# A change to a kernel

A Trainium2 kernel in raw Bass. Each change is traced through the code before it is run; then its result is given, and at the end why.

## The inputs

The reference program's inputs, by name, type and shape:

~~~text
x: float32 [8, 256, 512]
ctx_512: float32 [8, 256, 128]
L0_attn_W_in: float32 [2368, 512]
L0_attn_conv_w: float32 [1280, 4]
L0_attn_dt_bias: float32 [64]
L0_attn_A_log: float32 [64]
L0_attn_D: float32 [64]
L0_attn_norm_w: float32 [1024]
L0_attn_W_out: float32 [512, 1024]
L0_ffn_router_logits: float32 [512, 8]
L0_ffn_gating_einsum: float32 [8, 2, 512, 512]
L0_ffn_linear: float32 [8, 512, 512]
L0_ffn_per_expert_scale: float32 [8]
L0_ffn_router_scale: float32 [512]
~~~

## The kernel

This version passes the check below. Parts that the changes do not touch are left out, as marked.

~~~python
from contextlib import ExitStack
import concourse.bass as bass
import numpy as np
from concourse import mybir
F32 = mybir.dt.float32
BF16 = mybir.dt.bfloat16
F16 = mybir.dt.float16
I32 = mybir.dt.int32
ALU = mybir.AluOpType
ACT = mybir.ActivationFunctionType
AX = mybir.AxisListType
P = 128
NB, L, DIM = 8, 256, 512
TPB = L // P
NT = NB * TPB
KD = DIM // P
HID, NH, HP, NS = 1024, 64, 16, 128
CONV = HID + 2 * NS
NCZ, NCX = HID // P, CONV // P
TAPS = 4
HG = 4
NG = NH // HG
DROWS = 3 * (NG + HG)
QH, KVH, DH = 32, 8, 16
SLOT = 64
NE, EH = 8, 512
MT = (2 * NT * P + NE * (P - 1)) // P
WR = 4
LN_EPS, RMS_EPS, ROUTER_EPS = 1e-5, 1e-5, 1e-6
NPR = QH // 2
PARTS = 3 * DH
NHALF = NG // 2
PER_B = TPB * NG
UNITS = [(b, c, hf) for b in range(NB) for c in range(TPB) for hf in range(2)]
NS_STEPS = len(UNITS) * NHALF
PAIRS = [4, 0, 1, 2, 3]
ITEMS = [(kh, par, t, quad) for kh in range(2) for par in range(2) for t in range(TPB) for quad in range(4)]
ODD = [(quad + par) % 2 for kh, par, t, quad in ITEMS]
LEAD = 5
NORMED = [(0, 2, -44), (2, 4, -13), (4, 16, -11)]
ROUTED = [(3, 0, 8), (6, 8, 14), (7, 14, 16)]
def sweeps():
    left = [[(t, k) for t in range(TPB) for k in range(KVH)] for odd in range(2)]
    order = []
    for p in range(len(ITEMS)):
        odd = 1 - ODD[(p - LEAD) % len(ITEMS)]
        order.append((*left[odd].pop(0), odd))
    return order
SWEEPS = sweeps()
class Steps:
    def __init__(self, e, sem):
        self.e, self.sem, self.n = e, sem, 0
    def settle(self, instruction):
        self.n += 1
        instruction.then_inc(self.sem, 1)
        self.e.wait_ge(self.sem, self.n)
def numbered(order):
    seen, nth = {}, {}
    for piece in order:
        seen[piece[0]] = nth[piece] = seen.get(piece[0], 0) + 1
    return nth
def mixer_slots():
    slots = {}
    def put(s, *pieces):
        slots.setdefault(s, []).extend(pieces)
    for i in range(NS_STEPS + 6):
        for s, stage in ((i - 6, "heads"), (i - 3, "mix"), (i - 2, "exp"), (i - 1, "bound"), (i, "decay")):
            if 0 <= s < NS_STEPS and (stage != "heads" or s % 2):
                put(i, ((stage + ("_v" if s % 2 else "_g")) if stage == "mix" else stage, s))
    for u, (b, c, hf) in enumerate(UNITS):
        v = NHALF * u
        if hf == 0:
            put(v - 1, ("cb", b, c))
            put(v, ("cb_mask", b, c))
        put(v + 2, ("x_turn", b, c, hf))
        put(v + 2.9, ("xdt", b, c, hf))
        put(v + 9, ("dx", b, c, hf))
        f = v + NHALF
        if c == 0:
            put(f + 1, ("state", b, c, hf))
# ... lines 81 to 104 left out
    for b in range(NB):
# ... lines 106 to 113 left out
        put(r + 5, ("dt", b))
        put(r + 7, ("dt_exp", b))
        put(r + 9, ("log1p", b, 0))
        put(r + 10, ("log1p", b, 1))
        put(r + 12, ("cum", b))
        put(r + 14, ("decays", b))
        put(r + 16, ("split", b, 0))
        put(r + 17, ("wdec", b))
        put(r + 18, ("split", b, 1))
        put(r + 20, ("split", b, 2), ("cum_out", b))
        put(r + 22, ("dt_turn", b))
        put(r + 24, ("dt_tok", b))
        for j, at in zip(PAIRS, (13, 17, 20, 24, 29)):
            put(r + at, ("x", b, j, 0))
            put(r + at + 1, ("x", b, j, 1))
            put(r + at + 2, ("x_copy", b, j))
            put(r + at + 3, ("taps", b, j, 0))
            put(r + at + 4, ("taps", b, j, 1))
            put(r + at + 5, ("x_tanh", b, j))
# ... lines 133 to 140 left out
    if stage in ("x", "z"):
# ... lines 142 to 155 left out
def shared_banks(order, size, use):
    at = {piece: n for n, piece in enumerate(order)}
    bank, opened_after, last = {}, {}, [None] * size
    for n, piece in enumerate(order):
        used = use(*piece)
        if used and used[0] not in bank:
            k = min(range(size), key=lambda i: -1 if last[i] is None else at[last[i]])
            if last[k] is not None:
                assert at[last[k]] < n, (piece, last[k])
                opened_after[piece] = last[k]
            bank[used[0]], last[k] = k, used[1]
    return bank, opened_after
def attention_slots():
    slots = {-54: [("freed",)], -len(ITEMS): [("v_init",)], -1: [("mixed",)], 1: [("router_in",)], 16: [("r_init",)]}
    def put(s, *pieces):
        slots.setdefault(s, []).extend(pieces)
# ... lines 172 to 230 left out
    def among(a):
        for at, end, first, width in ((-54, -40, NS_STEPS - 20, 9), (-40, -33, NS_STEPS - 11, 4.9), (-33, -1, NS_STEPS - 3, 19)):
            if at <= a < end:
                return first + width * (a - at) / (end - at)
        return last + 1 + a
# ... lines 236 to 243 left out
def layer_kernel(nc, A, out):
    x_rows = A["x"].rearrange("b s d -> (b s) d").rearrange("(t p) d -> p t d", p=P)
    ctx_rows = A["ctx_512"].rearrange("b s d -> (b s) d").rearrange("(t p) d -> p t d", p=P)
    tokens = nc.dram_tensor("normed_tokens", [(NT + 1) * P, DIM], F32).ap()
    cum_dram = [nc.dram_tensor(f"cum_scratch{i}", [3, NH, TPB, P], BF16).ap() for i in range(2)]
# ... lines 249 to 251 left out
    ORDER, MIXER = whole_order()
    nth = numbered([("a_exp",)] + ORDER)
    with ExitStack() as top:
        semaphore = lambda name: top.enter_context(nc.semaphore(name))
        piece_done = {stage: semaphore(stage) for stage in sorted({piece[0] for piece in nth})}
        def done(*piece):
            return piece_done[piece[0]], nth[piece]
        tensor_step, vector_step, scalar_step, gpsimd_step = (semaphore(f"{n}_step") for n in ("tensor", "vector", "scalar", "gpsimd"))
        load_ident, load_const, load_r, load_m = (semaphore(f"load_{n}") for n in ("ident", "const", "router", "moe"))
        load_x = [semaphore(f"load_x{i}") for i in range(2)]
        load_w = {kind: semaphore(f"load_w_{kind}") for kind in ("dt", "xbc", "z", "out")}
        store_cum, load_cum, load_ctx, load_max = (semaphore(n) for n in ("store_cum", "load_cum", "load_ctx", "load_max"))
        store_tokens = [semaphore(f"store_tokens{i}") for i in range(2)]
        load_e = [semaphore(f"load_e{i}") for i in range(WR)]
        def sb(stack, name, shape, dt=F32):
            return stack.enter_context(nc.sbuf_tensor(name, shape, dt))
        def bank(stack, name):
            return stack.enter_context(nc.psum_tensor(name, [P, 512], F32))
        x_sb = sb(top, "x_sb", [P, NT, DIM])
        ident = sb(top, "ident", [P, P])
        ident16 = sb(top, "ident16", [P, P], F16)
# ... lines 273 to 278 left out
        xbc = [sb(top, "xbc0", [P, NCX, L])]
# ... lines 280 to 284 left out
        with ExitStack() as st:
# ... lines 286 to 294 left out
            conv_w = sb(st, "conv_w", [P, NCX, TAPS])
            norm_w = sb(st, "norm_w", [P, NCZ])
            d_w = sb(st, "d_w", [P, NCZ])
            head_w = sb(st, "head_w", [NH, 4])
            causal = sb(st, "causal", [P, P])
            expand = sb(st, "expand", [NH, NCZ // 2, P])
            ones = sb(st, "ones", [P, 1])
            bn = sb(st, "bn", [P, NT, 6])
            mv = sb(st, "mv", [P, NT, 2])
            rows = sb(st, "rows", [P, 3, NT])
            rstats = sb(st, "rstats", [P, 4])
            xbc.append(sb(st, "xbc1", [P, NCX, L]))
            select_f = xbc[0][:, 0:NCZ, :].rearrange("p c t -> p (c t)")
            head_sign = zs[:, 0:2, :].rearrange("p c t -> p (c t)")
            dtT = sb(st, "dtT", [NH, 6, L])
            wdecT = sb(st, "wdecT", [NH, P])
            cum3 = sb(st, "cum3", [NH, 3, TPB, P], BF16)
            dt_tok = [sb(st, f"dt_tok{i}", [P, TPB, NH]) for i in range(2)]
            wdec_tok = [sb(st, f"wdec_tok{i}", [P, NH]) for i in range(2)]
            ecum = [sb(st, f"ecum{i}", [NH, P]) for i in range(2)]
            LT = sb(st, "LT", [P, TPB, NG, P], BF16)
            RT = sb(st, "RT", [P, TPB, HG * P], BF16)
            b_tok = sb(st, "b_tok", [P, NS])
            cbm = [sb(st, f"cbm{i}", [P, P]) for i in range(2)]
            xdt = [sb(st, f"xdt{i}", [P, NH // 2, 2 * HP]) for i in range(2)]
            state = sb(st, "state", [P, HID])
            decay = [sb(st, f"decay{i}", [P, HG * P]) for i in range(4)]
            mix = [sb(st, f"mix{i}", [P, HG * P]) for i in range(5)]
            eexp = sb(st, "eexp", [P, 512])
            dx = sb(st, "dx", [P, 512])
            squares = sb(st, "squares", [P, 512])
            yz = [sb(st, f"yz{i}", [P, NCZ, P]) for i in range(2)]
        work_bank, work_after = shared_banks(ORDER, 5, bank_use)
        work = lambda *use: work_ps[work_bank[use]]
        work16 = lambda *use: work(*use)[:, :].bitcast(F16)
        score_ps = decay_ps
        heads_of = lambda hf: slice(hf * NH // 2, (hf + 1) * NH // 2)
        mixed = lambda s: ("mix_v" if s % 2 else "mix_g", s)
        logit = sb(top, "logit", [P, NT, NE])
        sel = [sb(top, f"sel{i}", [P, NT, NE]) for i in range(3)]
        weight = sb(top, "weight", [P, NT, NE])
        value = sb(top, "value", [P, 2, 2, NT])
        before = sb(top, "before", [P, P])
# ... lines 338 to 372 left out
        N_ITEMS = len(ITEMS)
        with ExitStack() as st:
# ... lines 375 to 401 left out
            out_init, scatter = semaphore("out_init"), semaphore("scatter")
            gather = [semaphore(f"gather{i}") for i in range(3)]
            counted, owners_known, places_v, places_g, places_used, spread, ids_known, rows_known = (
                semaphore(n) for n in ("counted", "owners_known", "places_v", "places_g", "places_used", "spread", "ids_known", "rows_known"))
            x_turned, turn_copied, gated, gelu_done, upped, act_done, act_turned, downed, y_done = (
                semaphore(n) for n in ("x_turned", "turn_copied", "gated", "gelu_done", "upped", "act_done", "act_turned", "downed", "y_done"))
        turn_of_x = lambda i: 2 * i - 1 if i else 0
        turn_of_act = lambda i: 2 * i + 2 if i < MT - 1 else 2 * MT - 1
        PLACED = [(c, t) for c in range(2) for t in range(NT)]
        by_gpsimd = [n for n, (c, t) in enumerate(PLACED) if t % 3 == 2]
        by_vector = [n for n, (c, t) in enumerate(PLACED) if t % 3 != 2]
        def root_guess(e, own, v, y, tmp):
            own.settle(e.tensor_scalar(tmp.bitcast(I32), v.bitcast(I32), 1, None, ALU.arith_shift_right))
            return e.tensor_scalar(y.bitcast(I32), tmp.bitcast(I32), -1.0, float(0x5F3759DF), ALU.mult, ALU.add)
        def root_newton(e, own, v, y, tmp):
            for i in range(3):
                own.settle(e.tensor_tensor(tmp, y, y, ALU.mult))
                own.settle(e.tensor_tensor(tmp, tmp, v, ALU.mult))
                own.settle(e.tensor_scalar(tmp, tmp, -0.5, 1.5, ALU.mult, ALU.add))
                m = e.tensor_tensor(y, y, tmp, ALU.mult)
                if i < 2:
                    own.settle(m)
            return m
        def variance_guess(e, own, mv, rows, ts):
            own.settle(e.tensor_scalar(rows[:, 0, ts], mv[:, ts, 1], LN_EPS, None, ALU.add))
            return root_guess(e, own, rows[:, 0, ts], rows[:, 1, ts], rows[:, 2, ts])
        def channels(e, ps, at, b, col, width):
            for k in range(KD):
                m = e.matmul(ps[0:width, at:at + L], w_in[:, k, col:col + width], xnT[b % 2][:, k, :], start=(k == 0), stop=(k == KD - 1))
            return m
        def turned(e, ps, source, n=4):
            for k in range(n):
                m = e.transpose(ps[:, k * P:(k + 1) * P], source(k), (ident16 if ps.dtype == F16 else ident)[:, :])
            return m
        def tensor_mixer(e, piece):
# ... lines 437 to 448 left out
            elif stage in ("x", "z"):
                b, j, half = key
                if b == 0 and half == 0:
                    e.wait_ge(load_w["xbc" if stage == "x" else "z"], 16)
                col = (HID if stage == "x" else 0) + (2 * j + half) * P
                channels(e, work(stage, b, j), half * L, b, col, P).then_inc(piece_done[stage], 1)
            elif stage == "dt_turn":
                b, = key
# ... lines 457 to 461 left out
            elif stage == "cb":
# ... lines 463 to 465 left out
                if c == 0:
                    e.transpose(ps[:, P:2 * P], bc[:, NCZ, 0:P], ident[:, :])
                e.matmul(ps[:, 0:P], bc[:, NCZ, tok], bc[:, NCZ + 1, tok], start=True, stop=True).then_inc(piece_done[stage], 1)
            elif stage == "x_turn":
                b, c, hf = key
# ... lines 471 to 473 left out
            elif stage == "state":
                b, c, hf = key
                e.wait_ge(*done("xdt", b, c, hf))
                e.matmul(work(*piece)[:, :], b_tok[:, :], xw[:, heads_of(hf), :].rearrange("p h w -> p (h w)"), start=True, stop=True).then_inc(piece_done[stage], 1)
            elif stage == "expand":
                b, c, hf = key
# ... lines 480 to 489 left out
            elif stage == "ones":
                e.wait_ge(*done("fold", *key))
                e.matmul(work(*piece)[:, 0:1], squares[:, 0:P], ones[:, 0:1], start=True, stop=True).then_inc(piece_done[stage], 1)
            elif stage == "out":
                tile, part = key
                if part == 0:
                    e.wait_ge(*done("yz", tile // TPB, tile % TPB, 1))
                    if tile == 0:
                        e.wait_ge(*done("scale_out"))
                for ct in (2 * part, 2 * part + 1):
                    m = e.matmul(work(stage, tile)[:, :], yz[tile % 2][:, ct, :], w_out[:, ct, :], start=(ct == 0), stop=(ct == NCZ - 1))
                m.then_inc(piece_done[stage], 1)
            elif stage == "decay":
                s, = key
                b, c, hf = UNITS[s // NHALF]
                if s % PER_B == 0:
                    e.wait_ge(load_cum, 16 * 8 * (b + 1))
                if s >= 3:
                    e.wait_ge(*done("bound", s - 3))
                rows = slice(64 * (b % 2), 64 * (b % 2) + DROWS)
                e.matmul(decay_ps[s % 3][:, :], LT[rows, c, hf * NHALF + s % NHALF, :], RT[rows, c, :], start=True, stop=True).then_inc(piece_done[stage], 1)
            elif stage == "heads":
                s, = key
                u, ct = s // NHALF, s % NHALF // 2
                b, c, hf = UNITS[u]
                if ct == 0:
                    e.wait_ge(*done("xdt", b, c, hf))
                e.wait_ge(*done("mix_g", s - 1))
                e.wait_ge(*done("mix_v", s))
                for odd in range(2):
# ... lines 520 to 524 left out
        def scalar_mixer(e, own, piece):
            stage, *key = piece
            if stage == "xn_copy":
                b, t = key
                e.wait_ge(*done("xn_turn", b, t))
                if b >= 2 and t == 0:
                    e.wait_ge(*done("z", b - 2, 3, 1))
                ps = work("xn_turn", b, t)
                e.activation(xnT[b % 2][:, :, t * P:(t + 1) * P], ps[:, :].rearrange("p (k j) -> p k j", k=KD), ACT.Copy).then_inc(piece_done[stage], 1)
            elif stage == "constants":
                e.wait_ge(load_const, 16 * 11)
                e.activation(head_w[:, 2:3], head_w[:, 1:2], ACT.Exp).then_inc(piece_done["a_exp"], 1)
            elif stage == "dt_exp":
                b, = key
                e.wait_ge(*done("dt", b))
                if b:
                    e.wait_ge(*done("dt_turn", b - 1))
                    e.wait_ge(*done("split", b - 1, 2))
                own.settle(e.activation(dtT[:, 0, :], work("dt", b)[0:NH, 0:L], ACT.Identity, bias=head_w[:, 0:1]))
                own.settle(e.activation(dtT[:, 1, :], dtT[:, 0, :], ACT.Abs))
                own.settle(e.activation(dtT[:, 2, :], dtT[:, 1, :], ACT.Exp, scale=-1.0))
                e.activation(dtT[:, 3, :], dtT[:, 2, :], ACT.Ln, bias=1.0).then_inc(piece_done[stage], 1)
            elif stage == "decays":
# ... lines 548 to 553 left out
                e.activation(wdecT[:, :], dtT[:, 0, 0:P], ACT.Exp, bias=dtT[:, 0, P - 1:P], scale=-1.0)
                e.activation(ecum[b % 2][:, :], dtT[:, 0, P:2 * P], ACT.Exp).then_inc(piece_done[stage], 1)
            elif stage == "dt_tok":
                b, = key
# ... lines 558 to 576 left out
            elif stage == "x_tanh":
                b, j = key
                e.wait_ge(*done("taps", b, j, 1))
                if b >= 2:
                    e.wait_ge(*done("carry", b - 2, 1, 1))
                    e.wait_ge(*done("yz", b - 2, 1, 1))
                e.activation(xbc[b % 2][:, 2 * j:2 * j + 2, :], conv[(5 * b + PAIRS.index(j)) % 2][:, :, :], ACT.Tanh).then_inc(piece_done[stage], 1)
            elif stage == "z_tanh":
                b, j = key
# ... lines 586 to 588 left out
                ps = work("z", b, j)
                e.activation(zs[:, 2 * j:2 * j + 2, :], ps[:, :].rearrange("p (c t) -> p c t", c=2), ACT.Tanh, scale=0.5).then_inc(piece_done[stage], 1)
            elif stage == "state_copy":
                b, c, hf = key
# ... lines 593 to 603 left out
                b, c, hf = key
                u = UNITS.index(tuple(key))
                e.wait_ge(*done("yz", *key))
                if u:
                    e.wait_ge(*done("ones", *UNITS[u - 1]))
                e.activation(squares[:, :].rearrange("p (c j) -> p c j", j=P), yz[(b * TPB + c) % 2][:, 4 * hf:4 * hf + 4, :], ACT.Square).then_inc(piece_done[stage], 1)
            elif stage == "bound":
                s, = key
                e.wait_ge(*done("decay", s))
                if s >= 4:
                    e.wait_ge(*done(*mixed(s - 4)))
                e.activation(decay[s % 4][:, :], decay_ps[s % 3][:, :], ACT.Relu, scale=-1.0).then_inc(piece_done[stage], 1)
            elif stage == "exp":
                s, = key
                e.wait_ge(*done("bound", s))
                e.activation(decay[s % 4][:, :], decay[s % 4][:, :], ACT.Exp, scale=-1.0).then_inc(piece_done[stage], 1)
        def mixing(e, s, c):
            cb = cbm[c][:, :].rearrange("p (o i) -> p o i", o=1).to_broadcast([P, HG, P])
            four = lambda a: a[:, :].rearrange("p (h i) -> p h i", h=HG)
            return e.tensor_tensor(four(mix[s % 5]), four(decay[s % 4]), cb, ALU.mult)
        def vector_mixer(e, own, piece):
            stage, *key = piece
            if stage == "bn":
                tile, = key
                if tile in (0, TPB):
                    e.wait_ge(load_x[tile // TPB], 16)
                e.bn_stats(bn[:, tile, :], x_sb[:, tile, :]).then_inc(piece_done[stage], 1)
            elif stage == "stats":
                first, end, _ = NORMED[key[0]]
# ... lines 633 to 635 left out
                own.settle(m)
                variance_guess(e, own, mv, rows, slice(first, end)).then_inc(piece_done[stage], 1)
            elif stage == "xn":
                b, t = key
                tile = b * TPB + t
                e.wait_ge(*done("newton", min(b, 2)))
                if b or t:
                    e.wait_ge(*done("xn_turn", b - 1 + t, 1 - t))
                e.tensor_scalar(xn[:, :], x_sb[:, tile, :], mv[:, tile, 0:1], rows[:, 1, tile:tile + 1], ALU.subtract, ALU.mult).then_inc(piece_done[stage], 1)
            elif stage == "constants":
                e.wait_ge(load_const, 16 * 11)
                e.memset(ones[:, :], 1.0)
                for i in range(2):
                    e.memset(raw[i][:, :, 0:TAPS - 1], 0.0)
                    e.memset(xdt[i][:, :, :], 0.0)
                e.wait_ge(load_ident, 16)
                e.tensor_copy(ident16[:, :], ident[:, :])
                for c in range(TPB):
                    e.tensor_copy(LT[:, c, :, :], select_f.rearrange("p (g j) -> p g j", j=P))
                    e.tensor_copy(RT[:, c, :], head_sign)
                e.tensor_scalar(conv_w[:, :, :], conv_w[:, :, :], 0.5, None, ALU.mult)
                e.wait_ge(*done("a_exp"))
# ... lines 658 to 679 left out
            elif stage == "split":
# ... lines 681 to 683 left out
                if i == 0:
                    e.wait_ge(*done("cum", b))
                    if b:
                        e.wait_ge(store_cum, 16 * b)
                else:
                    e.wait_ge(*done("split", b, i - 1))
                if i < 2:
                    own.settle(e.tensor_copy(part, src))
# ... lines 692 to 719 left out
            elif stage == "cb_mask":
                b, c = key
                e.wait_ge(*done("cb", b, c))
                if b:
                    e.wait_ge(*done("mix_g", PER_B * (b - 1) + NG * (c + 1) - 2))
                if c == 0:
                    if b:
                        e.wait_ge(*done("state", b - 1, 0, 1))
                    e.tensor_copy(b_tok[:, :], work("cb", b, c)[:, P:2 * P])
                e.tensor_tensor(cbm[c][:, :], work("cb", b, c)[:, 0:P], causal[:, :], ALU.mult).then_inc(piece_done[stage], 1)
            elif stage == "xdt":
                b, c, hf = key
# ... lines 732 to 734 left out
                if u >= 2:
                    e.wait_ge(*done("heads", NHALF * (u - 1) - 1))
                if c == 0:
                    if b:
# ... lines 739 to 751 left out
            elif stage == "yz":
                b, c, hf = key
                u = UNITS.index(tuple(key))
                tile, tok, cts = b * TPB + c, slice(c * P, (c + 1) * P), slice(4 * hf, 4 * hf + 4)
                e.wait_ge(*done("heads", NHALF * u + NHALF - 1))
                four = lambda a: a[:, :].rearrange("p (c j) -> p c j", j=P)
                y = yz[tile % 2][:, cts, :]
# ... lines 759 to 781 left out
            elif stage == "mix_v":
                s, = key
                b, c, hf = UNITS[s // NHALF]
                e.wait_ge(*done("exp", s))
                if s >= 5:
                    e.wait_ge(*done("heads", s - 4))
                if s % NHALF == 1:
                    e.wait_ge(*done("cb_mask", b, c))
                mixing(e, s, c).then_inc(piece_done[stage], 1)
        def gpsimd_mixer(e, own, piece):
            stage, *key = piece
            if stage == "newton":
                first, end, _ = NORMED[key[0]]
                e.wait_ge(*done("stats", *key))
                root_newton(e, own, rows[:, 0, first:end], rows[:, 1, first:end], rows[:, 2, first:end]).then_inc(piece_done[stage], 1)
            elif stage == "scale_out":
                e.wait_ge(load_const, 16 * 11)
                e.wait_ge(load_w["out"], 16)
                for c in range(NCZ):
                    m = e.tensor_scalar(w_out[:, c, :], w_out[:, c, :], norm_w[:, c:c + 1], 0.5, ALU.mult, ALU.mult)
                m.then_inc(piece_done[stage], 1)
            elif stage == "mix_g":
                s, = key
                b, c, hf = UNITS[s // NHALF]
                e.wait_ge(*done("exp", s))
                if s >= 5:
                    e.wait_ge(*done("heads", s - 5))
                if s % NHALF == 0:
                    e.wait_ge(*done("cb_mask", b, c))
                mixing(e, s, c).then_inc(piece_done[stage], 1)
# ... lines 812 to 831 left out
        def sync_constants(e):
            e.dma_start(x_sb[:, 0:TPB, :], x_rows[:, 0:TPB, :]).then_inc(load_x[0], 16)
            e.dma_start(conv_w[:, :, :], A["L0_attn_conv_w"].rearrange("(c p) k -> p c k", p=P)).then_inc(load_const, 16)
            e.dma_start(norm_w[:, :], A["c_norm_w"]).then_inc(load_const, 16)
            e.dma_start(d_w[:, :], A["c_D_channels"]).then_inc(load_const, 16)
            e.dma_start(head_w[:, 0:1], A["L0_attn_dt_bias"].rearrange("(h o) -> h o", o=1)).then_inc(load_const, 16)
            e.dma_start(head_w[:, 1:2], A["L0_attn_A_log"].rearrange("(h o) -> h o", o=1)).then_inc(load_const, 16)
            e.dma_start(causal[:, :], A["c_causal"]).then_inc(load_const, 16)
            e.dma_start(expand[:, :, :], A["c_expand"].rearrange("h (c p) -> h c p", p=P)).then_inc(load_const, 16)
            for i in range(2):
                e.dma_start(select_f[64 * i:64 * (i + 1), :], A["c_select"]).then_inc(load_const, 16)
                e.dma_start(head_sign[64 * i:64 * (i + 1), :], A["c_head_sign"]).then_inc(load_const, 16)
            e.wait_ge(load_w["xbc"], 16)
            e.dma_start(w_in[:, :, 0:HID], w_rows[:, :, 0:HID]).then_inc(load_w["z"], 16)
            e.dma_start(w_out[:, :, :], A["c_w_outT"].rearrange("(c p) d -> p c d", p=P)).then_inc(load_w["out"], 16)
            e.dma_start(x_sb[:, TPB:NT, :], x_rows[:, TPB:NT, :]).then_inc(load_x[1], 16)
            e.wait_ge(*done("constants"))
        def sync_mixer(e, piece):
            stage, *key = piece
            if stage == "cum_out":
                b, = key
                e.wait_ge(*done("split", b, 2))
                if b >= 2:
                    e.wait_ge(*done("decay", PER_B * (b - 1) - 1))
                rows, base = cum_dram[b % 2], 64 * (b % 2)
                e.dma_start(rows.rearrange("s h c j -> h s c j"), cum3[:, :, :, :]).then_inc(store_cum, 16)
                e.wait_ge(store_cum, 16 * (b + 1))
                for c in range(TPB):
                    e.dma_start(RT[base:base + 3 * NG, c, :].rearrange("p (h i) -> p h i", h=HG),
                                rows.rearrange("s (g h) c i -> (s g) c h i", h=HG)[:, c, :, :]).then_inc(load_cum, 16)
                    for s in range(3):
                        e.dma_start(LT[base + 3 * NG + HG * s:base + 3 * NG + HG * (s + 1), c, :, :],
                                    rows.rearrange("s (g h) c j -> s c h g j", h=HG)[s, c, :, :, :]).then_inc(load_cum, 16)
        def tensor_attention(e, piece):
            stage, *key = piece
            if stage == "mixed":
                e.wait_ge(*done("x_add", NT - 1))
            elif stage == "k_turn":
                b, t = key
                e.wait_ge(*done("k_lo", b, t))
                m = turned(e, work16(*piece), lambda k: k_st[t][:, k, :, :].rearrange("p a s -> p (a s)"), KVH)
                m.then_inc(piece_done[stage], 1)
            elif stage == "q_turn":
                b, t, half = key
                e.wait_ge(*done("q_lo", b, t))
                e.wait_ge(*done("q_dup", b, t))
# ... lines 878 to 897 left out
            elif stage == "score":
# ... lines 899 to 901 left out
                if s % N_ITEMS == 0:
                    e.wait_ge(load_max, 32 * (b + 1))
                e.wait_ge(*(done("exponent", s - 3) if s >= 3 else done("bound", NS_STEPS - 1)))
                e.matmul(score_ps[s % 3][:, :], kT[b % 3][base:base + PARTS + 1, k, t * P:(t + 1) * P],
                         qT[b % 3][base:base + PARTS + 1, 2 * k:2 * k + 2, :], start=True, stop=True).then_inc(piece_done[stage], 1)
            elif stage == "product":
                s, = key
# ... lines 909 to 932 left out
        def scalar_attention(e, piece):
# ... lines 934 to 936 left out
            elif stage == "freed":
                e.wait_ge(*done("z", NB - 1, NCZ // 2 - 1, 1))
                e.wait_ge(*done("x_gate", NB - 1, PAIRS[-1]))
            elif stage == "mixed":
                e.wait_ge(*done("x_add", NT - 1))
            elif stage == "k_hi":
                b, t = key
                both = ctx[b % 3][:, t, :, :].rearrange("p k (o d) -> p k o d", o=1).to_broadcast([P, KVH, 2, DH])
                e.wait_ge(load_ctx, 16 * (b + 1))
                if b:
                    e.wait_ge(*done("k_turn", b - 1, t))
                e.activation(k_st[t][:, :, :, 0:DH], both, ACT.Copy)
                e.activation(k_st[t][:, :, :, 2 * DH:3 * DH], both, ACT.Copy).then_inc(piece_done[stage], 1)
            elif stage == "q":
# ... lines 951 to 955 left out
                else:
                    e.wait_ge(*done("xn_turn", NB - 1, 1))
                e.activation(a_xn[t][:, :], x_sb[:, tile, :], ACT.Identity, bias=a_rows[:, 3, tile:tile + 1], scale=a_rows[:, 1, tile:tile + 1]).then_inc(piece_done[stage], 1)
            elif stage == "q_hi":
                b, t = key
# ... lines 961 to 964 left out
            elif stage == "q_copy_s":
                b, t, half = key
                e.wait_ge(*done("q_turn", b, t, half))
                if b >= 3 and t == 0:
                    e.wait_ge(*done("score", N_ITEMS * (b - 2) - 1))
                e.activation(qT[b % 3][:, NPR // 2:NPR, t * P:(t + 1) * P], work16("q_turn", b, t, half).rearrange("p (k j) -> p k j", j=P), ACT.Copy).then_inc(piece_done[stage], 1)
            elif stage == "exponent":
                s, = key
                e.wait_ge(*done("score", s))
                if s >= 12 and s % 4 == 0:
                    e.wait_ge(*done("product", s - 9))
                e.activation(prob[s % 12][:, :], score_ps[s % 3][:, :], ACT.Exp, scale=DH ** -0.5).then_inc(piece_done[stage], 1)
            elif stage == "pv_copy":
                b, g = key
# ... lines 979 to 983 left out
            elif stage == "r_xn":
# ... lines 985 to 987 left out
                if b:
                    e.wait_ge(*done("r_turn", b - 1, t))
                    e.wait_ge(store_tokens[t], 16 * b)
                e.activation(r_xn[t][:, :], x_sb[:, tile, :], ACT.Identity, bias=r_rows[:, 3, tile:tile + 1], scale=r_rows[:, 1, tile:tile + 1]).then_inc(piece_done[stage], 1)
            elif stage == "r_copy":
                b, t = key
# ... lines 994 to 997 left out
            elif stage == "c_exp":
                g, = key
                _, first, end = ROUTED[g]
                e.wait_ge(*done("c_logit", g))
                e.activation(weight[:, first:end, :], weight[:, first:end, :], ACT.Exp).then_inc(piece_done[stage], 1)
        def vector_attention(e, own, piece):
            stage, *key = piece
            if stage == "freed":
                e.wait_ge(*done("z", NB - 1, NCZ // 2 - 1, 1))
                e.wait_ge(*done("x_gate", NB - 1, PAIRS[-1]))
            elif stage == "a_init":
                i, = key
                if i == 0:
                    e.wait_ge(*done("z", NB - 2, NCZ // 2 - 1, 1))
                else:
                    e.wait_ge(*done("carry", NB - 2, 1, 1))
# ... lines 1014 to 1051 left out
            elif stage == "q_copy_v":
                b, t, half = key
                e.wait_ge(*done("q_turn", b, t, half))
                e.tensor_copy(qT[b % 3][:, 0:NPR // 2, t * P:(t + 1) * P], work16("q_turn", b, t, half).rearrange("p (k j) -> p k j", j=P)).then_inc(piece_done[stage], 1)
            elif stage == "max_fold":
                b, p = key
# ... lines 1058 to 1067 left out
            elif stage == "n_copy":
                b, = key
                e.wait_ge(*done("n_turn", b))
                if b >= 2:
                    e.wait_ge(load_max, 32 * (b - 1))
                e.tensor_copy(nmaxT[b % 2][:, :], work16("n_turn", b)[0:QH, 0:L]).then_inc(piece_done[stage], 1)
            elif stage == "pv_out":
# ... lines 1075 to 1088 left out
            elif stage == "r_stats":
# ... lines 1090 to 1096 left out
                own.settle(m)
                variance_guess(e, own, r_mv, r_rows, slice(b * TPB, (b + 1) * TPB)).then_inc(piece_done[stage], 1)
            elif stage == "r_keep":
                b, t = key
# ... lines 1101 to 1137 left out
            elif stage == "c_weight":
# ... lines 1139 to 1154 left out
                m.then_inc(piece_done[stage], 1)
        def row_newton(e, own, mv, rows, ts):
            own.settle(root_newton(e, own, rows[:, 0, ts], rows[:, 1, ts], rows[:, 2, ts]))
            own.settle(e.tensor_tensor(rows[:, 3, ts], mv[:, ts, 0], rows[:, 1, ts], ALU.mult))
            return e.tensor_scalar(rows[:, 3, ts], rows[:, 3, ts], -1.0, None, ALU.mult)
        def gpsimd_attention(e, own, piece):
# ... lines 1161 to 1165 left out
            elif stage == "q_newton":
                j, = key
                e.wait_ge(*done("q_stats", j))
                row_newton(e, own, a_mv, a_rows, slice(2 * TPB * j, 2 * TPB * (j + 1))).then_inc(piece_done[stage], 1)
            elif stage == "k_lo":
                b, t = key
# ... lines 1172 to 1178 left out
            elif stage == "v_in":
                b, t = key
                e.wait_ge(load_ctx, 16 * (b + 1))
                e.wait_ge(*done("v_init"))
                if b >= 2 and t == 0:
# ... lines 1184 to 1195 left out
            elif stage == "r_newton":
                b, = key
                e.wait_ge(*done("r_stats", b))
                row_newton(e, own, r_mv, r_rows, slice(b * TPB, (b + 1) * TPB)).then_inc(piece_done[stage], 1)
            elif stage == "c_newton":
                g, = key
# ... lines 1202 to 1204 left out
        def sync_attention(e, piece):
# ... lines 1206 to 1215 left out
            elif stage == "ctx_in":
                b, = key
                if b >= 3:
                    e.wait_ge(*done("v_in", b - 3, 1))
                    e.wait_ge(*done("k_lo", b - 3, 1))
                e.dma_start(ctx[b % 3][:, :, :, :].rearrange("p t k d -> p t (k d)"), ctx_rows[:, b * TPB:(b + 1) * TPB, :]).then_inc(load_ctx, 16)
                e.wait_ge(load_ctx, 16 * (b + 1))
            elif stage == "first_expert":
                e.dma_start(row_id[:, :], A["c_row_id"]).then_inc(load_m, 16)
# ... lines 1225 to 1228 left out
            elif stage == "n_out":
                b, = key
                e.wait_ge(*done("n_copy", b))
                for odd in range(2):
                    row = SLOT * odd + PARTS
                    e.dma_start(qT[b % 3][row:row + 1, :, :], nmaxT[b % 2][odd * NPR:(odd + 1) * NPR, :]).then_inc(load_max, 16)
                e.wait_ge(load_max, 32 * (b + 1))
            elif stage == "r_store":
                b, t = key
# ... lines 1238 to 1242 left out
        def tensor_experts(e):
# ... lines 1244 to 1247 left out
            e.matmul(up_ps[0][:, 0:NT * NE], m_ones[:, :], both, start=True, stop=True)
            e.matmul(gate_ps[0][:, 0:NT * NE], before[:, :], both, start=True, stop=True).then_inc(counted, 1)
            for n, (c, t) in enumerate(PLACED):
                if t == 0:
# ... lines 1252 to 1260 left out
            def turn_x(i):
                n = turn_of_x(i)
                e.wait_ge(gather[i % 3], 16 * (i // 3 + 1))
                if n >= 2:
                    e.wait_ge(turn_copied, n - 1)
                turned(e, mturn_ps[n % 2], lambda k: xg[i % 3][:, k * P:(k + 1) * P]).then_inc(x_turned, 1)
            def down(i):
                e.wait_ge(turn_copied, turn_of_act(i) + 1)
                if i >= 2:
                    e.wait_ge(y_done, i - 1)
                for k in range(KD):
                    m = e.matmul(down_ps[i % 2][:, :], actT[i % 2][:, k, :], w_e[:, bass.ds(place[i], 1), k, 2 * EH:].rearrange("p o n -> p (o n)"), start=(k == 0), stop=(k == KD - 1))
                m.then_inc(downed, 1)
# ... lines 1274 to 1295 left out
            def copy_x(i):
                e.wait_ge(x_turned, i + 1)
                if i >= 2:
                    e.wait_ge(upped, i - 1)
                e.activation(xgT[i % 2][:, :, :], mturn_ps[turn_of_x(i) % 2][:, :].rearrange("p (k j) -> p k j", k=KD), ACT.Copy).then_inc(turn_copied, 1)
# ... lines 1301 to 1312 left out
        def place_rows(e, n):
            c, t = PLACED[n]
            if n >= 12:
                e.wait_ge(places_used, n - 11)
            return e.tensor_scalar(places[n % 12][:, :], row_id[:, :], place_of[:, c, t:t + 1], None, ALU.is_equal)
# ... lines 1318 to 1371 left out
            def weigh(i):
                e.wait_ge(downed, i + 1)
                if i >= 3:
                    e.wait_ge(scatter, 16 * (i - 2))
                e.tensor_scalar(y_out[i % 3][:, :], down_ps[i % 2][:, :], row_w[:, i:i + 1], None, ALU.mult).then_inc(y_done, 1)
# ... lines 1377 to 1394 left out
            def fetch(i):
                if i >= 3:
                    e.wait_ge(x_turned, i - 2)
                e.indirect_dma_start(out=xg[i % 3][:, :], out_offset=None, in_=tokens,
                                     in_offset=bass.IndirectOffsetOnAxis(ap=ids[:, i:i + 1], axis=0)).then_inc(gather[i % 3], 16)
            def put_back(i):
                e.wait_ge(y_done, i + 1)
                e.wait_ge(*((scatter, 16 * i) if i else (out_init, 16 * (NT + 1))))
                e.indirect_dma_start(out=out, out_offset=bass.IndirectOffsetOnAxis(ap=ids[:, i:i + 1], axis=0),
                                     in_=y_out[i % 3][:, :], in_offset=None, compute_op=ALU.add).then_inc(scatter, 16)
# ... lines 1405 to 1412 left out
        def sync_experts(e):
            for t in range(NT):
                if t % TPB == 0:
                    e.wait_ge(*done("attend", t // TPB))
                e.dma_start(out[t * P:(t + 1) * P, :], x_sb[:, t, :]).then_inc(out_init, 16)
            e.dma_start(out[NT * P:(NT + 1) * P, :], x_sb[:, 0, :]).then_inc(out_init, 16)
            e.wait_ge(owners_known, 1)
            for i in range(1, MT):
                if i >= WR:
                    e.wait_ge(downed, i - WR + 1)
                expert = e.value_load(owner[0:1, 0, i:i + 1], min_val=0, max_val=NE - 1)
                at = e.value_load(owner[0:1, 1, i:i + 1], min_val=0, max_val=WR - 1)
                new = e.value_load(owner[0:1, 2, i:i + 1], min_val=0, max_val=1)
                e.dma_start(w_e[:, bass.ds(at, 1), :, :], expert_dram[:, bass.ds(expert, 1), :, :], cond=new).then_inc(load_e[i % WR], 16)
            e.wait_ge(out_init, 16 * (NT + 1))
            e.wait_ge(scatter, 16 * MT)
        with nc.Block() as block:
            @block.tensor
            def _(e):
                e.wait_ge(load_ident, 16)
                for piece in ORDER:
                    if piece in work_after:
                        e.wait_ge(*done(*work_after[piece]))
                    if piece[0] in MIXER:
                        tensor_mixer(e, piece)
                    else:
                        tensor_attention(e, piece)
                tensor_experts(e)
            @block.vector
            def _(e):
                own = Steps(e, vector_step)
                for piece in ORDER:
                    if piece[0] in MIXER:
                        vector_mixer(e, own, piece)
                    else:
                        vector_attention(e, own, piece)
                vector_experts(e, own)
            @block.scalar
            def _(e):
                own = Steps(e, scalar_step)
                e.dma_start(ident[:, :], A["c_ident"]).then_inc(load_ident, 16)
                e.dma_start(w_in[:, :, HID + CONV:HID + CONV + NH], w_rows[:, :, HID + CONV:HID + CONV + NH]).then_inc(load_w["dt"], 16)
                e.dma_start(w_in[:, :, HID:HID + CONV], w_rows[:, :, HID:HID + CONV]).then_inc(load_w["xbc"], 16)
                for piece in ORDER:
                    if piece[0] in MIXER:
                        scalar_mixer(e, own, piece)
                    else:
                        scalar_attention(e, piece)
                scalar_experts(e)
            @block.gpsimd
            def _(e):
                own = Steps(e, gpsimd_step)
                for piece in ORDER:
                    if piece[0] in MIXER:
                        gpsimd_mixer(e, own, piece)
                    else:
                        gpsimd_attention(e, own, piece)
                gpsimd_experts(e)
            @block.sync
            def _(e):
                sync_constants(e)
                for piece in ORDER:
                    if piece[0] in MIXER:
                        sync_mixer(e, piece)
                    else:
                        sync_attention(e, piece)
                sync_experts(e)
def shape_constants():
    j = np.arange(P)
    select = np.zeros((64, NG, P), np.float32)
    for part in range(3):
        for g in range(NG):
            select[part * NG + g, g, :] = 1.0
    sign = np.zeros((64, HG, P), np.float32)
    for part in range(3):
        for h in range(HG):
            sign[3 * NG + part * HG + h, h, :] = -1.0
    expand = np.zeros((NH, HID // 2), np.float32)
    for h in range(NH):
        expand[h, h % (NH // 2) * HP:(h % (NH // 2) + 1) * HP] = 1.0
    lower = (np.arange(NE)[None, :] < np.arange(NE)[:, None]).astype(np.float32).reshape(1, NE * NE)
    return {
        "c_ident": np.eye(P, dtype=np.float32),
        "c_causal": (j[:, None] <= j[None, :]).astype(np.float32),
        "c_select": select.reshape(64, NG * P),
        "c_head_sign": sign.reshape(64, HG * P),
        "c_expand": expand,
        "c_before": (j[:, None] < j[None, :]).astype(np.float32),
        "c_token_id": (np.arange(NT)[None, :] * P + j[:, None]).astype(np.float32),
        "c_tile_id": np.broadcast_to(np.arange(MT, dtype=np.float32), (P, MT)).copy(),
        "c_row_id": np.broadcast_to(j.astype(np.float32), (P, P)).copy(),
        "c_lower": np.broadcast_to(lower, (P, NE * NE)).copy(),
    }
def kernel(**inputs):
# ... lines 1507 to 1523 left out
    for name, value in arrays.items():
        feeds[name + "_dram"] = value
        aps[name] = nc.dram_tensor(name + "_dram", value.shape, mybir.dt.from_np(value.dtype), kind="ExternalInput").ap()
    out = nc.dram_tensor("out_dram", ((NT + 1) * P, DIM), F32, kind="ExternalOutput").ap()
# ... lines 1528 to 1531 left out
~~~

## The check

Each version is built for the chip and then run in the instruction-level simulator with its race detector on. The run must end, and the outputs must be finite and agree with the reference within bounds. A version can fail by a data race, a semaphore race, a deadlock, NaN or inf, wrong values, a read of memory that it has not written, or a refusal by the build. The simulator fills memory that was never written with NaN and refuses most reads of bytes that still belong to an earlier tile.

## Change 1, to the kernel above

~~~diff
--- before.py
+++ after.py
@@ -64,9 +64,13 @@
     def put(s, *pieces):
         slots.setdefault(s, []).extend(pieces)
     for i in range(NS_STEPS + 6):
-        for s, stage in ((i - 6, "heads"), (i - 3, "mix"), (i - 2, "exp"), (i - 1, "bound"), (i, "decay")):
+        for s, stage in ((i - 6, "heads"), (i - 3, "mix"), (i - 2, "exp")):
             if 0 <= s < NS_STEPS and (stage != "heads" or s % 2):
                 put(i, ((stage + ("_v" if s % 2 else "_g")) if stage == "mix" else stage, s))
+        if i < NS_STEPS:
+            if i % 2 == 0:
+                put(i, ("decay", i), ("decay", i + 1))
+            put(i, ("bound", i))
     for u, (b, c, hf) in enumerate(UNITS):
         v = NHALF * u
         if hf == 0:
@@ -120,7 +124,8 @@
         put(r + 16, ("split", b, 0))
         put(r + 17, ("wdec", b))
         put(r + 18, ("split", b, 1))
-        put(r + 20, ("split", b, 2), ("cum_out", b))
+        put(r + 20, ("split", b, 2), ("cum_out", b), ("cum_in", b, 0))
+        put(r + PER_B + 2, ("cum_in", b, 1))
         put(r + 22, ("dt_turn", b))
         put(r + 24, ("dt_tok", b))
         for j, at in zip(PAIRS, (13, 17, 20, 24, 29)):
@@ -260,7 +265,8 @@
         load_ident, load_const, load_r, load_m = (semaphore(f"load_{n}") for n in ("ident", "const", "router", "moe"))
         load_x = [semaphore(f"load_x{i}") for i in range(2)]
         load_w = {kind: semaphore(f"load_w_{kind}") for kind in ("dt", "xbc", "z", "out")}
-        store_cum, load_cum, load_ctx, load_max = (semaphore(n) for n in ("store_cum", "load_cum", "load_ctx", "load_max"))
+        store_cum, load_ctx, load_max = (semaphore(n) for n in ("store_cum", "load_ctx", "load_max"))
+        load_cum = [semaphore(f"load_cum{c}") for c in range(TPB)]
         store_tokens = [semaphore(f"store_tokens{i}") for i in range(2)]
         load_e = [semaphore(f"load_e{i}") for i in range(WR)]
         def sb(stack, name, shape, dt=F32):
@@ -304,7 +310,7 @@
             rows = sb(st, "rows", [P, 3, NT])
             rstats = sb(st, "rstats", [P, 4])
             xbc.append(sb(st, "xbc1", [P, NCX, L]))
-            select_f = xbc[0][:, 0:NCZ, :].rearrange("p c t -> p (c t)")
+            select_f = xbc[0][:, 0:NCZ // 2, :].rearrange("p c t -> p (c t)")
             head_sign = zs[:, 0:2, :].rearrange("p c t -> p (c t)")
             dtT = sb(st, "dtT", [NH, 6, L])
             wdecT = sb(st, "wdecT", [NH, P])
@@ -312,13 +318,13 @@
             dt_tok = [sb(st, f"dt_tok{i}", [P, TPB, NH]) for i in range(2)]
             wdec_tok = [sb(st, f"wdec_tok{i}", [P, NH]) for i in range(2)]
             ecum = [sb(st, f"ecum{i}", [NH, P]) for i in range(2)]
-            LT = sb(st, "LT", [P, TPB, NG, P], BF16)
+            LT = sb(st, "LT", [P, TPB, NG // 2, P], BF16)
             RT = sb(st, "RT", [P, TPB, HG * P], BF16)
             b_tok = sb(st, "b_tok", [P, NS])
             cbm = [sb(st, f"cbm{i}", [P, P]) for i in range(2)]
             xdt = [sb(st, f"xdt{i}", [P, NH // 2, 2 * HP]) for i in range(2)]
             state = sb(st, "state", [P, HID])
-            decay = [sb(st, f"decay{i}", [P, HG * P]) for i in range(4)]
+            decay = [sb(st, f"decay{i}", [P, HG * P]) for i in range(5)]
             mix = [sb(st, f"mix{i}", [P, HG * P]) for i in range(5)]
             eexp = sb(st, "eexp", [P, 512])
             dx = sb(st, "dx", [P, 512])
@@ -502,12 +508,12 @@
             elif stage == "decay":
                 s, = key
                 b, c, hf = UNITS[s // NHALF]
-                if s % PER_B == 0:
-                    e.wait_ge(load_cum, 16 * 8 * (b + 1))
-                if s >= 3:
-                    e.wait_ge(*done("bound", s - 3))
-                rows = slice(64 * (b % 2), 64 * (b % 2) + DROWS)
-                e.matmul(decay_ps[s % 3][:, :], LT[rows, c, hf * NHALF + s % NHALF, :], RT[rows, c, :], start=True, stop=True).then_inc(piece_done[stage], 1)
+                if s % NG == 0:
+                    e.wait_ge(load_cum[c], 16 * 8 * (b + 1))
+                if s % 2 == 0 and s >= 2:
+                    e.wait_ge(*done("bound", s - 2))
+                rows = slice(64 * (s % 2), 64 * (s % 2) + DROWS)
+                e.matmul(decay_ps[s % 3][:, :], LT[rows, c, (hf * NHALF + s % NHALF) // 2, :], RT[rows, c, :], start=True, stop=True).then_inc(piece_done[stage], 1)
             elif stage == "heads":
                 s, = key
                 u, ct = s // NHALF, s % NHALF // 2
@@ -532,7 +538,7 @@
                 ps = work("xn_turn", b, t)
                 e.activation(xnT[b % 2][:, :, t * P:(t + 1) * P], ps[:, :].rearrange("p (k j) -> p k j", k=KD), ACT.Copy).then_inc(piece_done[stage], 1)
             elif stage == "constants":
-                e.wait_ge(load_const, 16 * 11)
+                e.wait_ge(load_const, 16 * 10)
                 e.activation(head_w[:, 2:3], head_w[:, 1:2], ACT.Exp).then_inc(piece_done["a_exp"], 1)
             elif stage == "dt_exp":
                 b, = key
@@ -610,17 +616,17 @@
             elif stage == "bound":
                 s, = key
                 e.wait_ge(*done("decay", s))
-                if s >= 4:
-                    e.wait_ge(*done(*mixed(s - 4)))
-                e.activation(decay[s % 4][:, :], decay_ps[s % 3][:, :], ACT.Relu, scale=-1.0).then_inc(piece_done[stage], 1)
+                if s >= 5:
+                    e.wait_ge(*done(*mixed(s - 5)))
+                e.activation(decay[s % 5][:, :], decay_ps[s % 3][:, :], ACT.Relu, scale=-1.0).then_inc(piece_done[stage], 1)
             elif stage == "exp":
                 s, = key
                 e.wait_ge(*done("bound", s))
-                e.activation(decay[s % 4][:, :], decay[s % 4][:, :], ACT.Exp, scale=-1.0).then_inc(piece_done[stage], 1)
+                e.activation(decay[s % 5][:, :], decay[s % 5][:, :], ACT.Exp, scale=-1.0).then_inc(piece_done[stage], 1)
         def mixing(e, s, c):
             cb = cbm[c][:, :].rearrange("p (o i) -> p o i", o=1).to_broadcast([P, HG, P])
             four = lambda a: a[:, :].rearrange("p (h i) -> p h i", h=HG)
-            return e.tensor_tensor(four(mix[s % 5]), four(decay[s % 4]), cb, ALU.mult)
+            return e.tensor_tensor(four(mix[s % 5]), four(decay[s % 5]), cb, ALU.mult)
         def vector_mixer(e, own, piece):
             stage, *key = piece
             if stage == "bn":
@@ -643,7 +649,7 @@
                     e.wait_ge(*done("xn_turn", b - 1 + t, 1 - t))
                 e.tensor_scalar(xn[:, :], x_sb[:, tile, :], mv[:, tile, 0:1], rows[:, 1, tile:tile + 1], ALU.subtract, ALU.mult).then_inc(piece_done[stage], 1)
             elif stage == "constants":
-                e.wait_ge(load_const, 16 * 11)
+                e.wait_ge(load_const, 16 * 10)
                 e.memset(ones[:, :], 1.0)
                 for i in range(2):
                     e.memset(raw[i][:, :, 0:TAPS - 1], 0.0)
@@ -795,7 +801,7 @@
                 e.wait_ge(*done("stats", *key))
                 root_newton(e, own, rows[:, 0, first:end], rows[:, 1, first:end], rows[:, 2, first:end]).then_inc(piece_done[stage], 1)
             elif stage == "scale_out":
-                e.wait_ge(load_const, 16 * 11)
+                e.wait_ge(load_const, 16 * 10)
                 e.wait_ge(load_w["out"], 16)
                 for c in range(NCZ):
                     m = e.tensor_scalar(w_out[:, c, :], w_out[:, c, :], norm_w[:, c:c + 1], 0.5, ALU.mult, ALU.mult)
@@ -838,8 +844,8 @@
             e.dma_start(head_w[:, 1:2], A["L0_attn_A_log"].rearrange("(h o) -> h o", o=1)).then_inc(load_const, 16)
             e.dma_start(causal[:, :], A["c_causal"]).then_inc(load_const, 16)
             e.dma_start(expand[:, :, :], A["c_expand"].rearrange("h (c p) -> h c p", p=P)).then_inc(load_const, 16)
+            e.dma_start(select_f, A["c_select"]).then_inc(load_const, 16)
             for i in range(2):
-                e.dma_start(select_f[64 * i:64 * (i + 1), :], A["c_select"]).then_inc(load_const, 16)
                 e.dma_start(head_sign[64 * i:64 * (i + 1), :], A["c_head_sign"]).then_inc(load_const, 16)
             e.wait_ge(load_w["xbc"], 16)
             e.dma_start(w_in[:, :, 0:HID], w_rows[:, :, 0:HID]).then_inc(load_w["z"], 16)
@@ -850,18 +856,22 @@
             stage, *key = piece
             if stage == "cum_out":
                 b, = key
+                rows = cum_dram[b % 2]
                 e.wait_ge(*done("split", b, 2))
-                if b >= 2:
-                    e.wait_ge(*done("decay", PER_B * (b - 1) - 1))
-                rows, base = cum_dram[b % 2], 64 * (b % 2)
                 e.dma_start(rows.rearrange("s h c j -> h s c j"), cum3[:, :, :, :]).then_inc(store_cum, 16)
                 e.wait_ge(store_cum, 16 * (b + 1))
-                for c in range(TPB):
+            elif stage == "cum_in":
+                b, c = key
+                rows = cum_dram[b % 2]
+                if b:
+                    e.wait_ge(*done("decay", PER_B * (b - 1) + NG * (c + 1) - 1))
+                for half in range(2):
+                    base = 64 * half
                     e.dma_start(RT[base:base + 3 * NG, c, :].rearrange("p (h i) -> p h i", h=HG),
-                                rows.rearrange("s (g h) c i -> (s g) c h i", h=HG)[:, c, :, :]).then_inc(load_cum, 16)
+                                rows.rearrange("s (g h) c i -> (s g) c h i", h=HG)[:, c, :, :]).then_inc(load_cum[c], 16)
                     for s in range(3):
                         e.dma_start(LT[base + 3 * NG + HG * s:base + 3 * NG + HG * (s + 1), c, :, :],
-                                    rows.rearrange("s (g h) c j -> s c h g j", h=HG)[s, c, :, :, :]).then_inc(load_cum, 16)
+                                    rows.rearrange("s (g two h) c j -> two s c h g j", two=2, h=HG)[half, s, c, :, :, :]).then_inc(load_cum[c], 16)
         def tensor_attention(e, piece):
             stage, *key = piece
             if stage == "mixed":
@@ -1479,10 +1489,10 @@
                 sync_experts(e)
 def shape_constants():
     j = np.arange(P)
-    select = np.zeros((64, NG, P), np.float32)
+    select = np.zeros((2, 64, NG // 2, P), np.float32)
     for part in range(3):
         for g in range(NG):
-            select[part * NG + g, g, :] = 1.0
+            select[g % 2, part * NG + g, g // 2, :] = 1.0
     sign = np.zeros((64, HG, P), np.float32)
     for part in range(3):
         for h in range(HG):
@@ -1494,7 +1504,7 @@
     return {
         "c_ident": np.eye(P, dtype=np.float32),
         "c_causal": (j[:, None] <= j[None, :]).astype(np.float32),
-        "c_select": select.reshape(64, NG * P),
+        "c_select": select.reshape(P, NG // 2 * P),
         "c_head_sign": sign.reshape(64, HG * P),
         "c_expand": expand,
         "c_before": (j[:, None] < j[None, :]).astype(np.float32),
~~~

### Trace

1. Hunks in order.
   - `mixer_slots` step loop: `decay` i and i+1 are put together in even slot i, and `bound` moves from slot s+1 to slot s.
   - Slots: new piece `("cum_in", b, 0)` at r+20 and `("cum_in", b, 1)` at r+34 (PER_B = 2·16 = 32).
   - Semaphores: `load_cum` becomes a list of two, one per c.
   - `select_f` covers 4 of xbc0's channel blocks, and `LT` has 8 blocks per c instead of 16. `decay` grows from 4 buffers to 5.
   - Tensor `decay`: new waits, rows chosen by `s % 2`, block `g // 2`.
   - Constants waits 16·11 become 16·10 in three places. `bound`, `exp` and `mixing` use `s % 5`.
   - Sync: one select DMA. `cum_out` loses its decay wait, and `cum_in` performs the loads.
   - `shape_constants`: select becomes (2, 64, 8, 128), reshaped to (128, 1024).

2. PSUM banks of the paired decays. `decay_ps[s % 3]`, with a wait only on even s: `done("bound", s - 2)`. For s=2: bank 2 is new, and bound 0 is waited. s=3 writes bank 0, last read by bound 0: closed. For s=4: bank 1 was read by bound 1, and bound 2 is waited; bounds are counted in order on one engine, so bound 1 is included. s=5 writes bank 2, read by bound 2: closed. s=254 waits bound 252; its bank 2 was read by bound 251. s=255 takes bank 0, read by bound 252. While the pair runs, bound s-1 may read bank (s-1)%3, which is neither bank of the pair.

3. Do the two row tiles collide? Decay s uses rows 0:60 and s+1 uses 64:124 (DROWS = 3·20 = 60). The Trainium skill's PSUM page says different row tiles may not access one bank at the same time; the neighbours s and s+1 sit in different banks. Its TensorE page states that matmuls start and complete in program order, so the count on the `decay` semaphore remains meaningful. Start partition 64 was already used for odd b, and bf16 operands of 60 rows are unchanged.

4. Five decay buffers. `bound` s waits `mixed(s - 5)`, then writes `decay[s % 5]`, last read by that same mix; exp s-5 came before that mix through `done("exp", s)`. For s=5: mix_v 0 does not exist; `mixed(5-5)` gives mix_g 0, reading decay[0]. For s=255: mixed(250), mix_g, buffer 0. All of `bound`, `exp` and `mixing` use `% 5`. No index is left at 4 in the printed lines.

5. Can the new order deadlock? In slot i tensor meets heads i-6 before decay i. Heads i-6 needs mixes from slots i-4 and i-3, and those need exps from slots i-5 and i-4. Decay i needs bound i-2, in slot i-2. Scalar meets exp i-2 before bound i, and bound i needs mix i-5, in slot i-2, plus decay i, which stands earlier in the same slot. For odd i, decay i was put in slot i-1. Every such wait points backwards. The last: i=254 puts decays 254 and 255, and bound 255 falls in slot 255, inside `i < NS_STEPS` (32·8 = 256).

6. Constant counts. Seven DMAs (conv_w, norm_w, d_w, two head_w, causal, expand), one select, two sign: 10, so 160. The three printed waits are 16·10. Hidden waits on `load_const` cannot be seen, but the diff shows no other alteration, and the printed stages are the readers of these constants at start. `select_f` is [128, 4·256 = 1024], `c_select` is [128, 1024], and the copy into `LT[:, c, :, :]` is 8·128 = 1024. Every byte of LT gets a value.

7. Does the arithmetic keep its groups? g = hf·8 + s%8, whose parity is s%2 since hf·8 is even; block g//2. `select[g % 2, part * NG + g, g // 2]` sets row 64·(g%2)+16·part+g. For g=5: half 1, rows 69, 85, 101, block 2; decay s=5 reads rows 64:124, block 2. RT rows `base:base + 48` receive all 16 groups in both halves. The sign rows 48..59 of RT come from `head_sign`, loaded in both halves.

8. LT's loaded rows. `"s (g two h) c j -> two s c h g j"` with two=2, h=4 splits head = (2g+two)·4+h. `[half, s, c]` leaves [4, 8, 128], and the destination `LT[base+48+4s : +4, c, :, :]` is [4, 8, 128]. Group 2·g+half lands in block g of that half. The destination takes its partitions from dim 0; both sides have a contiguous last dim.

9. Semaphore counts of `load_cum[c]`. Each `cum_in` issues 2·(1+3) = 8 DMAs: 128. The wait is 16·8·(b+1): b=0 128, b=3 512, b=7 1024. Could a later batch fill an earlier wait? `cum_in(b, c)` first waits decay 32(b-1)+16(c+1)-1, which runs after the decay that waited on batch b-1 of that c. So batch b starts only after the earlier wait has passed.

10. Overwriting LT and RT. The single buffer is now shared by all b. For b=1, c=0 the wait is decay 15, the last of chunk 0; for c=1 it is decay 31. For b=7: decays 207 and 223. These are the last readers. The first writer, vector `constants`, is covered by `e.wait_ge(*done("constants"))` in `sync_constants`.

11. The removed wait in `cum_out`: `done("decay", PER_B * (b - 1) - 1)` also protected `cum_dram[b % 2]` from being overwritten while b-2's loads still read it. Is something left? Sync runs `cum_in(b-1, 0)` and `cum_in(b-1, 1)` before `cum_out(b)` if the bases r are 32 apart: the latter at r_b+2 against r_b+20. `cum_in(b-1, 1)` waits decay 32(b-2)+31, and decay 32(b-2)+16 waited for all `load_cum[1]` loads of b-2, decay 32(b-2) for `load_cum[0]`. So for b=2, decay 31 closes both. The definition of r is left out; only a spacing under 14 would reverse the order.

12. Does sync starve a decay? `cum_in(b, 1)` waits decay 32b-1, which needs only batch b-1; decay 32b+16 follows it. `cum_in(b, 0)` waits decay 32b-17. No circle forms. Reading follows the store: `store_cum` reaches 16·(b+1) in `cum_out(b)` on the same queue, earlier in the same slot.

13. Space and aliasing. LT goes from 8192 to 4096 bytes, decay adds 2048: the mixer's stack shrinks by 2048. Buffers after LT move down, while attention buffers allocated after `st` closes keep their addresses. Could an early attention write now hit `RT` or `xdt`? Attention's allocations and several waits are left out; engines that wait for `x_add` of tile NT-1 in `mixed` are past all mixer use. Nothing printed shows an early buffer reaching above LT's start, which has not moved. `score` still waits bound 255 before reusing `decay_ps`.

14. New names. `whole_order` and `bank_use` are left out; `cum_in` comes from `mixer_slots` like `cum_out`, has its own branch, and `piece_done` takes its name from `nth`. One more semaphore there and one more for `load_cum` is small growth.

15. Weighing: no printed line yields a fault. The riskiest new access is the store into `cum_dram[b % 2]` with no direct wait; `cum_in(b-1, 1)`'s decay wait closes it. The shifted addresses under hidden attention allocations remain the chief doubt. The forecast is that the version passes.

Verdict before the run: it passes the check (chance of passing: 79 in 100).

### Result

The version passed the check. It also gave the right result on a Trainium2 chip.

## Why change 1 passed

A near version failed with a semaphore race:

~~~text
SemaphoreRace: PE (I-133) waits for semaphore $220 load_cum >= 128, which can be met by SP (I-19585) (incremented it to 16), SP (I-19586) (incremented it to 32), SP (I-19587) (incremented it to 48), SP (I-19588) (incremented it to 64), SP (I-19589) (incremented it to 80), SP (I-19590) (incremented it to 96), SP (I-19591) (incremented it to 112), SP (I-19592) (incremented it to 128) and also by SP (I-19593) (incremented it to 144), SP (I-19594) (incremented it to 160), SP (I-19595) (incremented it to 176), SP (I-19596) (incremented it to 192), SP (I-19597) (incremented it to 208), SP (I-19598) (incremented it to 224), SP (I-19599) (incremented it to 240), SP (I-19600) (incremented it to 256): [cut]
~~~

From that version to this one:

~~~diff
--- before.py
+++ after.py
@@ -266,5 +266,6 @@
         load_x = [semaphore(f"load_x{i}") for i in range(2)]
         load_w = {kind: semaphore(f"load_w_{kind}") for kind in ("dt", "xbc", "z", "out")}
-        store_cum, load_cum, load_ctx, load_max = (semaphore(n) for n in ("store_cum", "load_cum", "load_ctx", "load_max"))
+        store_cum, load_ctx, load_max = (semaphore(n) for n in ("store_cum", "load_ctx", "load_max"))
+        load_cum = [semaphore(f"load_cum{c}") for c in range(TPB)]
         store_tokens = [semaphore(f"store_tokens{i}") for i in range(2)]
         load_e = [semaphore(f"load_e{i}") for i in range(WR)]
@@ -509,5 +510,5 @@
                 b, c, hf = UNITS[s // NHALF]
                 if s % NG == 0:
-                    e.wait_ge(load_cum, 16 * 8 * (s // NG + 1))
+                    e.wait_ge(load_cum[c], 16 * 8 * (b + 1))
                 if s % 2 == 0 and s >= 2:
                     e.wait_ge(*done("bound", s - 2))
@@ -868,8 +869,8 @@
                     base = 64 * half
                     e.dma_start(RT[base:base + 3 * NG, c, :].rearrange("p (h i) -> p h i", h=HG),
-                                rows.rearrange("s (g h) c i -> (s g) c h i", h=HG)[:, c, :, :]).then_inc(load_cum, 16)
+                                rows.rearrange("s (g h) c i -> (s g) c h i", h=HG)[:, c, :, :]).then_inc(load_cum[c], 16)
                     for s in range(3):
                         e.dma_start(LT[base + 3 * NG + HG * s:base + 3 * NG + HG * (s + 1), c, :, :],
-                                    rows.rearrange("s (g two h) c j -> two s c h g j", two=2, h=HG)[half, s, c, :, :, :]).then_inc(load_cum, 16)
+                                    rows.rearrange("s (g two h) c j -> two s c h g j", two=2, h=HG)[half, s, c, :, :, :]).then_inc(load_cum[c], 16)
         def tensor_attention(e, piece):
             stage, *key = piece
~~~

The easiest place to break is the wait of `decay` on its loaded rows. Each `cum_in` issues 2·(1+3) = 8 DMAs, 128 counts, and for b = 0 no decay holds `cum_in` back: its decay wait stands under `if b:`. So the loads for c = 0 and c = 1 can be in flight together.

In the near version both chunks raised one `load_cum`, and the first decay waited `16 * 8 * (s // NG + 1)` = 128. The message gives the result: I-19585 to I-19592 raise it to 128, I-19593 to I-19600 to 256, and the wait of I-133 can be met by either set. These are likely `cum_in(0, 0)`, `cum_in(0, 1)` and decay 0; the message names no pieces.

The rule comes from the message and, for the chip, from the Trainium skill's DMA page: when in-flight DMAs share a semaphore, later completions can fill the count before earlier data has landed. No chip run of the near version is shown.

Here `load_cum[c]` counts one chunk only, against `16 * 8 * (b + 1)`. The next batch of that chunk waits `done("decay", PER_B * (b - 1) + NG * (c + 1) - 1)`, which follows the decay that waited for the previous batch. Before any wait of 128·(b+1) passes, only its own batches can count.

The trace in hindsight. The forecast was right. Step 9 decided it: 8 DMAs per `cum_in`, 128 per batch, and a decay wait before the next batch of the same c. It did not spell out the mixing of c = 0 and c = 1 counts, which the split semaphore removes.

Step 12 is false in one detail: "earlier in the same slot" holds for c = 0 only. `cum_in(b, 1)` is put at r + 34, 14 slots after `cum_out` at r + 20; the order still holds.

Step 5 is also false in one detail: by the printed `put` calls, heads stand only in odd slots and decays only in even ones, so for odd i decay i, in slot i-1, comes before heads i-6 on the tensor engine. An odd decay has no `bound` wait of its own, so the waits still point backwards.

Step 15 ranked the `cum_dram` store as riskiest; the near run points to the semaphore.

Steps 5, 11, 13 and 14 rested partly on left-out lines: the merged order, the spacing of r, the attention buffers. The pass leaves no fault seen there in the simulator, and the chip run gave right values.

To carry over. When one group of DMA loads is split into groups that can be in flight together, check that no wait's count can be filled by another group's increments or by a later batch's: for example, as here, give each group its own semaphore, and order its next batch after the earlier wait or after the increments which that wait counts.
